# A change to a kernel

A Trainium2 kernel in raw Bass. Each change is traced through the code before it is run; then its result is given, and at the end why.

## The inputs

From the reference program:

~~~python
kernel_name = 'mk_xattn_ffn_d2_seqx_r8_3eaf5f'
~~~

The reference program's inputs, by name, type and shape:

~~~text
x: float32 [32, 56, 128]
ctx_1024: float32 [32, 1500, 128]
mask_1x1xSxS2_ik0: int32 [1, 1, 56, 1500]
mask_1x1xSxS2_bk0: bool [1, 1, 56, 1500]
L0_xattn_Wq: float32 [128, 128]
L0_xattn_bq: float32 [128]
L0_xattn_Wk: float32 [128, 128]
L0_xattn_bk: float32 [128]
L0_xattn_Wv: float32 [128, 128]
L0_xattn_bv: float32 [128]
L0_xattn_Wo: float32 [128, 128]
L0_xattn_bo: float32 [128]
L0_ffn_gate_w: bfloat16 [32, 128]
L0_ffn_bias: float32 [32]
L0_ffn_W1: bfloat16 [32, 128, 64]
L0_ffn_W3: bfloat16 [32, 128, 64]
L0_ffn_W2: bfloat16 [32, 64, 128]
L0_ffn_sw1: bfloat16 [64, 128]
L0_ffn_sw3: bfloat16 [64, 128]
L0_ffn_sw2: bfloat16 [128, 64]
L1_xattn_Wq: float32 [128, 128]
L1_xattn_bq: float32 [128]
L1_xattn_Wk: float32 [128, 128]
L1_xattn_bk: float32 [128]
L1_xattn_Wv: float32 [128, 128]
L1_xattn_bv: float32 [128]
L1_xattn_Wo: float32 [128, 128]
L1_xattn_bo: float32 [128]
L1_ffn_Wr: float32 [128, 8]
L1_ffn_br: float32 [8]
L1_ffn_W1: float32 [8, 128, 256]
L1_ffn_b1: float32 [8, 256]
L1_ffn_W2: float32 [8, 256, 128]
L1_ffn_b2: float32 [8, 128]
~~~

## The kernel

This version passes the check below. Parts that the changes do not touch are left out, as marked.

~~~python
from contextlib import ExitStack
import concourse.bass as bass
from concourse import mybir
ALU = mybir.AluOpType
ACT = mybir.ActivationFunctionType
AX = mybir.AxisListType
F32 = mybir.dt.float32
BF16 = mybir.dt.bfloat16
I32 = mybir.dt.int32
U32 = mybir.dt.uint32
U8 = mybir.dt.uint8
P = 128
NB = 32
S = 56
D = 128
H = 16
DH = D // H
SK = 1500
KT = 12
KP = SK // KT
HALF = 64
NS = NB // 2
HP = H // 2
HQ = HP * S
VW = DH + 1
# ... lines 26 to 34 left out
E0, I0, TOPK, CAP = 32, 64, 4, 2 * 512 * 4 // 32
E1, F1 = 8, 256
# ... lines 37 to 39 left out
def above_zero(eng, sem, value):
    if isinstance(value, int) and value <= 0:
        return
    eng.wait_ge(sem, value)
def wait_apart(dve, T, sem, value):
    above_zero(dve, sem, value)
    dve.memset(T.carrier[:, :], 0.0)
def constants_and_loads(nc, ctx, A, T):
    sem = lambda n: ctx.enter_context(nc.semaphore(n))
    zeroed, loaded, made = sem("tiles_zeroed"), sem("inputs_loaded"), sem("constants_made")
    T.n_loads = 0
    with nc.Block() as block:
        @block.sync
        def _(sp):
# ... lines 54 to 73 left out
            sp.wait_ge(zeroed, 8)
            for par in range(2):
                rows = slice(HALF * par, HALF * par + S)
# ... lines 77 to 85 left out
            with nc.allow_non_contiguous_dma(reason="expert weights, once"):
                load(T.w1[0][:, 0:16, :].rearrange("p u (j i) -> p (u j) i", j=2),
                     A["L0_ffn_W1"].rearrange("e d i -> d e i"))
                load(T.w3[:, 0:16, :].rearrange("p u (j i) -> p (u j) i", j=2),
                     A["L0_ffn_W3"].rearrange("e d i -> d e i"))
                load(T.w2[0][:, 0:16, :], A["L0_ffn_W2"].rearrange("(u j) i d -> (j i) u d", j=2))
                load(T.b1[:, :, 0], A["L1_ffn_b1"].rearrange("e (a f) -> f (e a)", a=2))
            sp.wait_ge(loaded, 16 * T.n_loads)
# ... lines 94 to 107 stand in the diff
        def _(pool):
            n = [0]
            def made_by(ins):
                ins.then_inc(made, 1)
                n[0] += 1
                pool.wait_ge(made, n[0])
            def one_where_zero(tile, base, pattern, mult=1):
                made_by(pool.memset(tile, 0.0))
                made_by(pool.affine_select(out=tile, in_=tile, compare_op=ALU.not_equal, fill=1.0,
                                           base=base, pattern=pattern, channel_multiplier=mult))
            one_where_zero(T.ident[:, :], 0, [[-1, P]])
            one_where_zero(T.ident_b[:, :], 0, [[-1, P]])
            made_by(pool.memset(T.headmask[:, :], 1.0))
            made_by(pool.affine_select(out=T.headmask[:, :], in_=T.headmask[:, :], compare_op=ALU.is_ge,
                                       fill=0.0, base=0, pattern=[[-DH, H]], channel_multiplier=1))
            made_by(pool.affine_select(out=T.headmask[:, :], in_=T.headmask[:, :], compare_op=ALU.is_ge,
                                       fill=0.0, base=DH - 1, pattern=[[DH, H]], channel_multiplier=-1))
            for j in range(4):
                first = VW * j + DH if j < 3 else DH
                one_where_zero(T.densel[:, j, :], -first, [[-32, 4], [0, 32]])
# ... lines 128 to 135 stand in the diff
            made_by(pool.iota(T.iota_i[:, :], pattern=[[1, E0]], base=0, channel_multiplier=0))
            made_by(pool.tensor_copy(T.iota_f[:, :], T.iota_i[:, :]))
            made_by(pool.memset(T.turn[:, :], 0.0))
            made_by(pool.memset(T.rowvalid[:, :], 0.0))
            for par in range(2):
                pool.memset(T.idq[:, :], 0.0) if par == 0 else None
                made_by(pool.memset(T.rowvalid[HALF * par:HALF * par + S, :], 1.0))
            made_by(pool.tensor_tensor(T.idq[:, :], T.ident[:, 0:S], T.ident[:, HALF:HALF + S], ALU.add))
def prepare(nc, ctx, A, T):
    sem = lambda n: ctx.enter_context(nc.semaphore(n))
    turned, masks_made, step = sem("weights_turned"), sem("masks_made"), sem("prepare_step")
    big = [T.psum[:, b, :] for b in range(8)]
    with nc.Block() as block:
        @block.tensor
        def _(pe):
# ... lines 151 to 165 left out
            ins.then_inc(turned, 1)
        @block.vector
        def _(dve):
            n = [0]
            def after(ins):
                ins.then_inc(step, 1)
                n[0] += 1
                dve.wait_ge(step, n[0])
# ... lines 174 to 211 left out
            dve.wait_ge(turned, 1)
# ... lines 213 to 224 left out
def normalise(nc, ctx, T, name, weights=None):
    sem = lambda n: ctx.enter_context(nc.semaphore(f"{name}_{n}"))
    stats_done, moments_done, std_done, xn_done = sem("stats"), sem("moments"), sem("std"), sem("xn")
    step, turned, copied = sem("step"), sem("turned"), sem("copied")
    loaded = None if weights is None else sem("loaded")
    with nc.Block() as block:
# ... lines 231 to 240 left out
        def _(dve):
# ... lines 242 to 245 left out
            dve.wait_ge(moments_done, NS)
            dve.tensor_scalar(T.var[:, :], T.moments[:, :, 1], EPS, None, ALU.add).then_inc(step, 1)
            dve.wait_ge(std_done, 1)
            dve.reciprocal(T.rstd[:, :, 0], T.std[:, :]).then_inc(step, 1)
            dve.wait_ge(step, 2)
            with dve.Fori(0, NS) as i:
                dve.tensor_scalar(T.xn[:, i, :], T.x[:, i, :], T.moments[:, i, 0:1], T.rstd[:, i, :],
                                  ALU.subtract, ALU.mult).then_inc(xn_done, 1)
        @block.scalar
        def _(act):
            act.wait_ge(step, 1)
            act.activation(T.std[:, :], T.var[:, :], ACT.Sqrt).then_inc(std_done, 1)
            for b in range(4):
                act.wait_ge(turned, b + 1)
                act.activation(T.xT[:, 4 * b:4 * b + 4, :].rearrange("p i t -> p (i t)"),
                               T.psum[:, b, :], ACT.Copy).then_inc(copied, 1)
        @block.tensor
        def _(pe):
            for i in range(NS):
                pe.wait_ge(xn_done, i + 1)
                ins = pe.transpose(T.psum[:, i // 4, P * (i % 4):P * (i % 4) + P], T.xn[:, i, :], T.ident[:, :])
                if i % 4 == 3:
                    ins.then_inc(turned, 1)
def queries(nc, ctx, T, layer):
    sem = lambda n: ctx.enter_context(nc.semaphore(f"q{layer}_{n}"))
    projected, done = sem("projected"), sem("done")
    with nc.Block() as block:
# ... lines 273 to 284 left out
        def _(dve):
            dve.tensor_tensor(T.x[:, :, :], T.x[:, :, :],
                              T.bo[:, layer, :].unsqueeze(1).to_broadcast([P, NS, D]), ALU.add).then_inc(done, 1)
def attention(nc, ctx, A, T, layer):
    sem = lambda n: ctx.enter_context(nc.semaphore(f"a{layer}_{n}"))
# ... lines 290 to 293 left out
    qs_up, qs_parts, qs_taken, qs_ready = sem("qs_up"), sem("qs_parts"), sem("qs_taken"), sem("qs_ready")
    k_ready, k_copied = sem("k_ready"), sem("k_copied")
    v_ready, v_copied = sem("v_ready"), sem("v_copied")
    g_ready, g_copied, mv_ready, mv_copied = sem("g_ready"), sem("g_copied"), sem("mv_ready"), sem("mv_copied")
    q_ready = sem("q_ready")
    first_ready, max_taken = sem("first_ready"), sem("max_taken")
    negm_ready, earg_ready, shift_ready, emask_ready, de_ready = sem("negm_ready"), sem("earg_ready"), sem("shift_ready"), sem("emask_ready"), sem("de_ready")
# ... lines 301 to 304 left out
    bank = [T.psum[:, j, :] for j in range(3)]
# ... lines 306 to 317 left out
    def after(i, par):
        return (i, 1) if par == 0 else (i + 1, 0)
    with nc.Block() as block:
        @block.sync
        def _(sp):
# ... lines 323 to 331 left out
            def step(i, par, first, last):
# ... lines 333 to 341 left out
        def _(pe):
# ... lines 343 to 364 left out
            def masked_values(n, to):
                pe.wait_ge(g_copied, n + 1)
                pe.matmul(bank[to][:, 0:D], T.gt[:, :], wv, start=True, stop=True).then_inc(mv_ready, 1)
# ... lines 368 to 373 left out
            def first_pass(n, p):
                if p == 0:
                    pe.wait_ge(k_copied, 3 * n + 3)
                    pe.wait_ge(q_ready, n + 1)
                else:
                    pe.wait_ge(max_taken, 8 * n + p)
                for j in range(3):
                    ins = pe.matmul(T.psum[:, j, 0:CHUNK], T.qbf[:, p].rearrange("k a q -> k (a q)"),
                                    T.kpart[0][:, CHUNK * j:CHUNK * j + CHUNK], start=True, stop=True)
                ins.then_inc(first_ready, 1)
            def prepare_next(n, i, par, t, late):
                if t == 0 and not late:
                    turn(i, par, 0, 1)
                    turn(i, par, 1, 2)
                if t == 1 and not late:
                    above_zero(pe, recip_ready, n - 1)
                    turn(i, par, 2, 0)
                    keys(n, 0, 1)
                    keys(n, 1, 2)
                if t == 2 and late:
                    pe.wait_ge(ctxT_copied, 3 * n + 3)
                    pe.wait_ge(k_copied, 3 * n + 1)
                    keys(n, 2, 1)
                    pe.wait_ge(k_copied, 3 * n + 2)
                    values(0, 2)
                if t == 3 and not late:
                    above_zero(pe, x_added, n - 1)
                    values(1, 0)
                    pe.wait_ge(k_copied, 3 * n + 3)
                    values(2, 1)
# ... lines 404 to 424 stand in the diff
                    for g in (2 * a, 2 * a + 1):
                        dst = scores_ps[t % 2][0:KP, a, 4 * S * (g % 2):4 * S * (g % 2) + 4 * S]
                        k = T.ks[:, par, g, KP * t:KP * t + KP]
                        pe.matmul(dst, k, T.qa[par][:, g].rearrange("r h q -> r (h q)"), start=(g % 2 == 0),
# ... lines 429 to 434 stand in the diff
                ins.then_inc(scores_ready, 1)
            def weigh(values_of, weights, start, stop):
                for g in range(4):
# ... lines 438 to 445 left out
            def weigh_tile(b, par, t):
                pe.wait_ge(probs_ready, KT * b + t + 1)
                if t == 0:
                    above_zero(pe, sums_copied, b)
                weigh(lambda c: T.v[par][0:KP, t, c:c + 32], T.probs[t % 3][0:KP, :], t == 0, False)\
                    .then_inc(probs_used, 1)
            def weigh_masked(b, par):
                pe.wait_ge(de_ready, 2 * (b + 1))
                weigh(lambda c: T.mv9[par][:, c:c + 32], T.de[par][:, :, :].rearrange("r h q -> r (h q)"),
# ... lines 455 to 461 stand in the diff
                ins.then_inc(den_ready, 1)
            def project(b, i, par):
                pe.wait_ge(attn_ready, b + 1)
                rows = slice(HALF * par, HALF * par + S)
                for j in range(4):
# ... lines 467 to 473 stand in the diff
            def step(i, par, first, last):
                b = 2 * i + par
# ... lines 476 to 495 stand in the diff
                        else:
                            pe.wait_ge(recip_ready, b)
                        project(b - 1, *((i, 0) if par else (i - 1, 1)))
                    if not last:
                        prepare_next(b + 1, ni, npar, t, True)
# ... lines 501 to 507 stand in the diff
                    project(b, i, par)
            steps(pe, step)
        @block.scalar
        def _(act):
            def copy_turned(n, j, src):
                if j == 0:
                    above_zero(act, v_ready, 3 * n)
                act.wait_ge(ctxT_ready, 3 * n + j + 1)
                act.activation(T.ctxT[:, CHUNK * j:CHUNK * j + CHUNK], bank[src][:, 0:CHUNK], ACT.Copy)\
                   .then_inc(ctxT_copied, 1)
            def copy_keys(n, par, j, src):
# ... lines 519 to 522 left out
                above_zero(act, first_ready, 8 * n)
                above_zero(act, stacked, STACKED * n)
                act.activation(T.kpart[0][:, CHUNK * j:CHUNK * j + CHUNK], bank[src][:, 0:CHUNK], ACT.Identity,
                               bias=T.bk[:, layer:layer + 1]).then_inc(k_copied, 1)
            def prepare_next(n, par, t):
                if t == 0:
                    copy_turned(n, 0, 1)
                    copy_turned(n, 1, 2)
                if t == 1:
                    copy_turned(n, 2, 0)
                    copy_keys(n, par, 0, 1)
# ... lines 534 to 540 stand in the diff
            for t in range(KT):
                prepare_next(0, 0, t)
            def copy_sums(b):
                act.wait_ge(sums_ready, b + 1)
                above_zero(act, attn_ready, b)
                act.activation(T.sums[:, :], sums_ps, ACT.Copy).then_inc(sums_copied, 1)
            def step(i, par, first, last):
# ... lines 548 to 559 stand in the diff
                    copy_sums(b)
            steps(act, step)
        @block.vector
        def _(dve):
            def prepare_next(n, par):
                v4 = T.v[par][:, :, 0:H * VW].rearrange("k t (h d) -> k t h d", d=VW)
                for j, src in ((0, 2), (1, 0), (2, 1)):
                    dve.wait_ge(v_ready, 3 * n + j + 1)
                    dve.tensor_tensor(v4[0:KP, 4 * j:4 * j + 4, :, 0:DH],
                                      bank[src][0:KP, :].rearrange("k (t h d) -> k t h d", t=4, h=H),
                                      T.bv[0:KP, layer, :].rearrange("k (h d) -> k h d", d=DH).unsqueeze(1)
                                      .to_broadcast([KP, 4, H, DH]), ALU.add).then_inc(v_copied, 1)
                dve.wait_ge(g_ready, n + 1)
                dve.tensor_copy(T.gt[:, 0:S], bank[2][:, 0:S])
                dve.tensor_copy(T.gt[:, HALF:HALF + S], bank[2][:, 0:S]).then_inc(g_copied, 1)
                dve.wait_ge(mv_ready, n + 1)
                dve.tensor_tensor(T.mv9[par][:, 0:H * VW].rearrange("q (h d) -> q h d", d=VW)[:, :, 0:DH],
                                  bank[0][:, 0:D].rearrange("q (h d) -> q h d", d=DH),
                                  T.countbv[:, layer, :].rearrange("q (h d) -> q h d", d=DH), ALU.add)\
                   .then_inc(mv_copied, 1)
# ... lines 580 to 584 left out
                dve.tensor_tensor(T.qleft[:, :], up, T.qa_rows[:, :], ALU.subtract).then_inc(qs_taken, 1)
                dve.wait_ge(qs_taken, n + 1)
# ... lines 587 to 593 left out
                for p in range(HP):
                    wait_apart(dve, T, first_ready, 8 * n + p + 1)
                    dve.tensor_tensor_reduce(out=T.junk[:, :].rearrange("q (j k) -> q j k", j=3), in0=three,
                                             in1=T.hide[:, layer, :].rearrange("q (j k) -> q j k", j=3),
                                             scale=1.0, scalar=NONE, op0=ALU.add, op1=ALU.max,
                                             accum_out=T.rowmax[:, p:p + 1]).then_inc(max_taken, 1)
                dve.wait_ge(max_taken, 8 * n + 8)
                above_zero(dve, de_ready, 2 * n)
                dve.tensor_scalar(T.negm[:, :], T.rowmax[:, :], T.floor[:, layer:layer + 1], -1.0,
                                  ALU.max, ALU.mult).then_inc(negm_ready, 1)
# ... lines 604 to 606 left out
                for a in range(2):
                    rows = slice(HALF * a, HALF * a + S)
                    dve.tensor_tensor(T.mvr[par][rows, a, :, :],
                                       T.idq[rows, :].unsqueeze(1).to_broadcast([S, HP, S]),
                                       T.negm[rows, :].unsqueeze(2).to_broadcast([S, HP, S]), ALU.mult)\
                        .then_inc(shift_ready, 1)
                above_zero(dve, sums_ready, n - 1)
                dve.wait_ge(emask_ready, n + 1)
                for a in range(2):
                    rows = slice(HALF * a, HALF * a + S)
# ... lines 617 to 620 left out
            def divide(b):
# ... lines 622 to 624 left out
                dve.tensor_tensor(T.attn[:, :], T.sums[:, :], T.recip[:, :], ALU.mult).then_inc(attn_ready, 1)
            def add_to_x(b, i, par):
                rows = slice(HALF * par, HALF * par + S)
# ... lines 628 to 634 left out
            def step(i, par, first, last):
# ... lines 636 to 646 left out
        def _(pool):
            def prepare_next(n, i, par):
                above_zero(pool, first_ready, 8 * n)
                above_zero(pool, scores_ready, KT * (n - 1))
                pool.tensor_tensor(T.turn[:, :], T.turn[:, :], T.turn[:, :], ALU.mult)
                q = T.qT[:, i, HALF * par:HALF * par + S]
                for a in range(2):
                    ins = pool.tensor_tensor(T.qbf[:, :, a, 0:S], q.unsqueeze(1).to_broadcast([P, HP, S]),
                                             T.headmask[:, HP * a:HP * a + HP].unsqueeze(2).to_broadcast([P, HP, S]),
                                             ALU.mult)
                ins.then_inc(q_ready, 1)
                for j in range(3):
                    cols = slice(CHUNK * j, CHUNK * j + CHUNK)
                    pool.wait_ge(k_copied, 3 * n + j + 1)
                    above_zero(pool, stacked, STACKED * n)
                    pool.tensor_tensor(T.kpart[1][:, cols], T.kf[:, cols], T.kpart[0][:, cols], ALU.subtract)\
                        .then_inc(step_split, 1)
                    pool.wait_ge(step_split, 6 * n + 2 * j + 1)
                    pool.tensor_tensor(T.kf[:, cols], T.kf[:, cols], T.kpart[0][:, cols], ALU.subtract)\
                        .then_inc(step_split, 1)
                    pool.wait_ge(step_split, 6 * n + 2 * j + 2)
                    pool.tensor_tensor(T.kpart[2][:, cols], T.kf[:, cols], T.kpart[1][:, cols], ALU.subtract)\
                        .then_inc(split, 1)
                pool.wait_ge(qs_parts, 4 * n + 4)
                for dst, rows, top in ((T.qa[par], T.qa_rows, P), (T.qb[par], T.qb_rows, 2 * GR)):
                    pool.tensor_tensor(dst[0:top, :, :, :],
                                       rows[0:top, :].rearrange("r (g q) -> r g q", q=S).unsqueeze(2)
                                       .to_broadcast([top, NG, 4, S]),
                                       T.groupmask[0:top, :].unsqueeze(1).unsqueeze(3)
                                       .to_broadcast([top, NG, 4, S]), ALU.mult).then_inc(qs_ready, 1)
            prepare_next(0, 0, 0)
            def step(i, par, first, last):
# ... lines 679 to 684 stand in the diff
        sem("logits"), sem("scored"), sem("step"), sem("chosen"), sem("counted"), sem("gated"), sem("turned"))
    top_done, idx_done = sem("top"), sem("idx")
    flat = lambda t: t.rearrange("p i e -> p (i e)")
    with nc.Block() as block:
        @block.tensor
        def _(pe):
            for i in range(NS):
                ins = pe.matmul(T.psum[:, 0, E0 * i:E0 * i + E0], T.xT[:, i, :], T.gw[:, :], start=True, stop=True)
            ins.then_inc(logits, 1)
            pe.wait_ge(chosen, 1)
            pe.matmul(T.psum[:, 1, :], T.earlier[:, :], flat(T.sel_b[:, :, :]), start=True, stop=True)
            pe.matmul(T.psum[:, 2, :], T.ones_b[:, :], flat(T.sel_b[:, :, :]), start=True, stop=True)\
# ... lines 697 to 712 stand in the diff
            def after(ins):
                ins.then_inc(step, 1)
                n[0] += 1
                dve.wait_ge(step, n[0])
            dve.wait_ge(scored, 1)
            after(dve.tensor_tensor(T.biased[:, :, :], T.score[:, :, :],
                                    T.ebias[:, :].unsqueeze(1).to_broadcast([P, NS, E0]), ALU.add))
            for i in range(NS):
# ... lines 721 to 723 left out
            dve.wait_ge(idx_done, NS)
# ... lines 725 to 731 left out
            dve.tensor_scalar(T.sel_b[:, :, :], T.sel[:, :, :], T.rowvalid[:, 0:1], None, ALU.mult)\
               .then_inc(chosen, 1)
            after(dve.tensor_tensor(T.gate[:, :, :], T.score[:, :, :], T.sel[:, :, :], ALU.mult))
            after(dve.tensor_reduce(T.wsum[:, :], T.gate[:, :, :], AX.X, ALU.add))
            after(dve.tensor_scalar(T.wsum[:, :], T.wsum[:, :], 1e-12, None, ALU.max))
            after(dve.reciprocal(T.wsum[:, :], T.wsum[:, :]))
            after(dve.tensor_tensor(T.gate[:, :, :], T.gate[:, :, :],
                                    T.wsum[:, :].unsqueeze(2).to_broadcast([P, NS, E0]), ALU.mult))
            dve.wait_ge(counted, 1)
            after(dve.memset(T.before[:, 0, :], 0.0))
            for i in range(1, NS):
                after(dve.tensor_tensor(T.before[:, i, :], T.before[:, i - 1, :],
# ... lines 744 to 750 stand in the diff
        sem("logits"), sem("shifted"), sem("expd"), sem("step"), sem("gated"), sem("turned"))
    top_done, idx_done = sem("top"), sem("idx")
    lg = T.score[:, :, 0:E1]
    with nc.Block() as block:
        @block.tensor
        def _(pe):
            for i in range(NS):
                ins = pe.matmul(T.psum[:, 0, E1 * i:E1 * i + E1], T.xT[:, i, :], T.wr[:, :], start=True, stop=True)
# ... lines 759 to 765 stand in the diff
        def _(act):
            act.wait_ge(shifted, 1)
            act.activation(T.biased[:, :, 0:E1], lg, ACT.Exp).then_inc(expd, 1)
            act.wait_ge(turned, 1)
            for b in range(4):
                act.activation(T.gateT[0:E1, P * 4 * b:P * 4 * b + 4 * P], T.psum[0:E1, 4 + b, :], ACT.Copy)
        @block.vector
        def _(dve):
            n = [0]
            def after(ins):
                ins.then_inc(step, 1)
                n[0] += 1
                dve.wait_ge(step, n[0])
            dve.wait_ge(logits, 1)
            after(dve.tensor_tensor(lg, T.psum[:, 0, 0:NS * E1].rearrange("p (i e) -> p i e", e=E1),
                                    T.br[:, :].unsqueeze(1).to_broadcast([P, NS, E1]), ALU.add))
            after(dve.tensor_reduce(T.wsum[:, :], lg, AX.X, ALU.max))
            dve.tensor_tensor(lg, lg, T.wsum[:, :].unsqueeze(2).to_broadcast([P, NS, E1]), ALU.subtract)\
               .then_inc(shifted, 1)
            dve.wait_ge(expd, 1)
            for i in range(NS):
                dve.max(T.top[:, i, :], T.biased[:, i, 0:E1]).then_inc(top_done, 1)
                dve.wait_ge(top_done, i + 1)
                dve.max_index(T.idx[:, i, :], T.top[:, i, :], T.biased[:, i, 0:E1]).then_inc(idx_done, 1)
            dve.wait_ge(idx_done, NS)
            after(dve.tensor_copy(T.idx_f[:, :, :], T.idx[:, :, :]))
            after(dve.tensor_reduce(T.wsum[:, :], T.biased[:, :, 0:E1], AX.X, ALU.add))
            after(dve.reciprocal(T.wsum[:, :], T.wsum[:, :]))
            after(dve.tensor_tensor(T.wsum[:, :], T.wsum[:, :], T.top[:, :, 0], ALU.mult))
# ... lines 795 to 801 stand in the diff
    act_done, prod_done, gated, down_done = sem("act_done"), sem("prod_done"), sem("gated"), sem("down_done")
    y_copied, y_turned = sem("y_copied"), sem("y_turned")
    units = 17 if layer == 0 else 16
# ... lines 805 to 810 stand in the diff
        unit(0, 0)
        with eng.Fori(0, 7) as k:
            unit(2 * k + 1, 1)
            unit(2 * k + 2, 0)
        for u in range(15, units):
            unit(u, u % 2)
    with nc.Block() as block:
        @block.tensor
        def _(pe):
            def down(u, par, c, first, last):
                m = 4 * u + c
                pe.wait_ge(gated, m + 1)
                pe.matmul(T.psum[:, c, 0:N], W2[par][:, :], T.hid[c % 2][:, :], start=first,
                          stop=last, skip_group_check=True).then_inc(down_done, 1)
            def unit(u, par, first, with_prev):
                pe.wait_ge(staged, u + 1)
                for c in range(TOKC):
                    m = 4 * u + c
                    hb = [T.psum[:, 4 + (per * c + k) % 4, 0:N] for k in range(per)]
                    if layer == 0:
                        above_zero(pe, gated, m - 1)
# ... lines 832 to 844 stand in the diff
                        down(u - 1, 1 - par, 3, False, False)
            unit(0, 0, True, False)
            down(0, 0, 3, True, False)
            with pe.Fori(0, 7) as k:
                unit(2 * k + 1, 1, False, False)
                unit(2 * k + 2, 0, False, True)
                down(2 * k + 2, 0, 3, False, False)
            for u in range(15, units):
                unit(u, u % 2, False, u > 15)
            down(units - 1, (units - 1) % 2, 3, False, True)
            if layer == 1:
                for c in range(TOKC):
                    ins = pe.matmul(T.psum[:, c, 0:N], T.b2[0:E1, :], chunk(gateT, c, E1), start=False,
                                    stop=True, skip_group_check=True)
                ins.then_inc(down_done, 1)
            pe.wait_ge(y_copied, TOKC)
            for i in range(NS):
                ins = pe.transpose(T.psum[:, 4 + i // 4, P * (i % 4):P * (i % 4) + P], T.xT[:, i, :], T.ident[:, :])
            ins.then_inc(y_turned, 1)
        @block.scalar
        def _(act):
            def unit(u, par):
# ... lines 867 to 873 stand in the diff
                    else:
                        act.activation(T.acted[c % 2][:, :], src, ACT.Gelu, bias=T.b1_now[par][:, :]).then_inc(act_done, 1)
            run(act, unit)
            act.wait_ge(down_done, 4 * units + layer)
            for c in range(TOKC):
                act.activation(chunk(T.xT, c), T.psum[:, c, 0:N].rearrange("p (i q) -> p i q", q=S), ACT.Copy)\
                   .then_inc(y_copied, 1)
# ... lines 881 to 887 stand in the diff
                    copies.insert(0, (T.b1_now, T.b1))
                above_zero(dve, down_done, 4 * (u - 1))
                for dst, src in copies:
                    ins = dve.tensor_scalar(dst[par][:, :], src[:, u, :], 1.0, None, ALU.mult)
                ins.then_inc(staged, 1)
            stage(0, 0)
            def unit(u, par):
                for c in range(TOKC):
                    m = 4 * u + c
                    if c == 2 and not (isinstance(u, int) and u == units - 1):
                        stage(u + 1, 1 - par)
                    dve.wait_ge(act_done, m + 1)
# ... lines 900 to 905 stand in the diff
                    dve.wait_ge(gate_ready, m + 1)
                    above_zero(dve, down_done, m - 1)
                    dve.tensor_tensor(T.hid[c % 2][:, :], T.prod[c % 2][:, :] if layer == 0 else T.acted[c % 2][:, :],
                                      T.psum[:, 4 + (per * c + per - 1) % 4, 0:N], ALU.mult).then_inc(gated, 1)
            run(dve, unit)
            dve.wait_ge(y_turned, 1)
            for b in range(4):
                dve.tensor_tensor(T.x[:, 4 * b:4 * b + 4, :], T.x[:, 4 * b:4 * b + 4, :],
                                  T.psum[:, 4 + b, :].rearrange("p (i d) -> p i d", d=D), ALU.add)
def cross_attention_ffn_kernel(nc, A, out):
    with ExitStack() as ctx:
        def sb(name, shape, dt=F32):
            return ctx.enter_context(nc.sbuf_tensor(name, shape, dt))
        T = Tiles()
        T.psum = ctx.enter_context(nc.psum_tensor("psum", [P, 8, 512], F32))
        T.masked = [-173.0 * 2.0 ** 59, 1e-9]
        T.x = sb("x_rows", [P, NS, D])
        T.xn = sb("xn", [P, NS, D])
        T.xT = sb("xT", [P, NS, P])
        T.qT = T.xn
        T.w_t = sb("w_t", [P, 2, 3, D])
        T.bq, T.bk = sb("bq", [P, 2]), sb("bk", [P, 2])
        T.bv, T.bo = sb("bv", [P, 2, D]), sb("bo", [P, 2, D])
        T.wo = sb("wo", [P, 2, 4, D])
        T.gw_in, T.gw = sb("gw_in", [E0, D], BF16), sb("gw", [P, E0])
        T.sw1_in, T.sw3_in = sb("sw1_in", [I0, D], BF16), sb("sw3_in", [I0, D], BF16)
        T.sw2_in = sb("sw2_in", [D, I0], BF16)
        T.ebias, T.wr, T.br = sb("ebias", [P, E0]), sb("wr", [P, E1]), sb("br", [P, E1])
        T.b1, T.b2 = sb("b1", [P, 16, 1]), sb("b2", [E1, D])
# ... lines 935 to 941 stand in the diff
        T.earlier, T.ones_b = sb("earlier", [P, P], BF16), sb("ones_b", [P, P], BF16)
        T.iota_i, T.iota_f, T.rowvalid = sb("iota_i", [P, E0], I32), sb("iota_f", [P, E0]), sb("rowvalid", [P, 1])
        T.idq = sb("idq", [P, S])
        T.hide = sb("hide", [P, 2, SK], BF16)
        T.mkT = sb("mkT", [P, 2, KT, S])
        T.shiftw = sb("shiftw", [P, 2, 2, SK], BF16)
        T.count, T.floor, T.tmp1 = sb("count", [P, 2]), sb("floor", [P, 2]), sb("tmp1", [P, 1])
        T.countbv = sb("countbv", [P, 2, D])
        T.stats, T.moments = sb("stats", [P, NS, 6]), sb("moments", [P, NS, 2])
        T.var, T.std, T.rstd = sb("var", [P, NS]), sb("std", [P, NS]), sb("rstd", [P, NS, 1])
        T.ctx = [sb(f"ctx{k}", [P, KT, D]) for k in range(2)]
        T.mask0 = T.ctx[0][:].rearrange("p t d -> p (t d)")[:, 0:SK].bitcast(I32)
        T.mask1 = T.ctx[1][:].rearrange("p t d -> p (t d)")[:, 0:SK // 4].bitcast(I32)
        T.ctxT = sb("ctxT", [P, SK])
        T.kf = sb("k_full", [P, SK])
        T.ks = sb("k_stacked", [P, 2, NG, SK], BF16)
        T.stackq, T.groupmask = sb("stackq", [P, NG, P]), sb("groupmask", [P, NG])
        T.qa_rows, T.qb_rows = sb("qa_rows", [P, NG * S], BF16), sb("qb_rows", [P, NG * S], BF16)
        T.qleft = sb("q_left", [P, NG * S])
        T.mk = T.kf[:, :].bitcast(BF16).rearrange("p (l k) -> p l k", l=2)
        T.kpart = [sb(f"k_part{k}", [P, SK], BF16) for k in range(3)]
        T.v = [sb(f"v{k}", [P, KT, VCOLS]) for k in range(2)]
        T.probs = [sb(f"probs{k}", [P, H * S]) for k in range(3)]
        T.w_in = T.probs[0][:, 0:6 * D].rearrange("p (l k n) -> p l k n", l=2, k=3)
        T.woa = T.probs[1][:, 0:4 * D].rearrange("p (j n) -> p j n", j=4)
        T.wo_in = T.probs[2][:, 0:D]
        T.qa = [sb(f"q_stacked_a{k}", [P, NG, 4, S], BF16) for k in range(2)]
        T.qb = [sb(f"q_stacked_b{k}", [P, NG, 4, S], BF16) for k in range(2)]
        T.qbf = sb("qbf", [P, HP, 2, HALF], BF16)
        T.mvr = [sb(f"shift_rows{k}", [P, 2, HP, S], BF16) for k in range(2)]
        T.de = [sb(f"masked_weights{k}", [P, H, S]) for k in range(2)]
        T.mv9 = [sb(f"masked_values{k}", [P, VCOLS]) for k in range(2)]
        T.gt = sb("masked_ctx", [P, P])
        T.junk = sb("junk", [P, SK], BF16)
# ... lines 976 to 986 stand in the diff
        T.gate = T.probs[2][:, 0:512].rearrange("p (i e) -> p i e", e=E0)
# ... lines 988 to 993 stand in the diff
        T.idx_f = T.attn[:, 0:NS * 8].rearrange("p (i e) -> p i e", e=8)
        T.wsum = sb("wsum", [P, NS])
        N = 8 * S
        T.acted = [T.ctxT[:, N * k:N * k + N] for k in range(2)]
        T.prod = [T.ctxT[:, 2 * N:3 * N], flat_k[0][:, 0:N]]
        T.hid = [T.kf[:, 512:512 + N], T.kf[:, 512 + N:512 + 2 * N]]
        T.carrier, T.turn = sb("carrier", [P, 1]), sb("turn", [P, 1])
# ... lines 1001 to 1043 left out
~~~

## The check

Each version is built for the chip and then run in the instruction-level simulator with its race detector on. The run must end, and the outputs must be finite and agree with the reference within bounds. A version can fail by a data race, a semaphore race, a deadlock, NaN or inf, wrong values, a read of memory that it has not written, or a refusal by the build. The simulator fills memory that was never written with NaN and refuses most reads of bytes that still belong to an earlier tile.

## Change 1, to the kernel above

~~~diff
--- before.py
+++ after.py
@@ -94,14 +94,13 @@
         @block.vector
         def _(dve):
             for tile, value in ((T.x, 0.0), (T.mask0, 1), (T.mask1, 0), (T.wo, 0.0), (T.w1[0], 0.0),
-                                (T.w3, 0.0), (T.w2[0], 0.0), (T.gateT, 0.0)):
+                                (T.w3, 0.0), (T.w2[0], 0.0), (T.mv9[0], 0.0)):
                 dve.memset(tile[:], value).then_inc(zeroed, 1)
-            for tile in (T.v[0], T.v[1], T.mv9[0], T.mv9[1], T.gt, T.mvr[0], T.mvr[1],
+            for tile in (T.v[0], T.v[1], T.mv9[1], T.gt, T.mvr[0], T.mvr[1],
                          T.de[0], T.de[1], T.qbf, T.woa):
                 dve.memset(tile[:], 0.0).then_inc(zeroed, 1)
             dve.memset(T.ones_b[:], 1.0)
-            dve.wait_ge(zeroed, 19)
-            dve.memset(T.gateT[32:64, :], 1.0)
+            dve.wait_ge(zeroed, 18)
             for v in T.v:
                 dve.memset(v[:, :, 0:H * VW].rearrange("p t (h d) -> p t h d", d=VW)[:, :, :, DH:VW], 1.0)
         @block.gpsimd
@@ -128,8 +127,11 @@
             one_where_zero(T.stackq[:, :, :], 0, [[-GR, NG], [0, NG], [-1, GR]])
             made_by(pool.memset(T.qb[0][:, :, :, :], 0.0))
             made_by(pool.memset(T.qb[1][:, :, :, :], 0.0))
-            one_where_zero(T.pick[0][:, :, :], 0, [[-2, 17], [-1, 2], [0, 64]])
-            one_where_zero(T.pick[1][:, :, :], 0, [[-1, 8], [0, 2], [0, P]])
+            for tile, pattern in ((T.pick[0], [[-2, 16], [-1, 2], [0, 64]]), (T.pick[1], [[-1, 8], [0, 2], [0, P]])):
+                made_by(pool.memset(tile[:, :, :], 0.0))
+                for r in range(3):
+                    made_by(pool.affine_select(out=tile[:, :, :], in_=tile[:, :, :], compare_op=ALU.not_equal,
+                                               fill=1.0, base=-E0 * r, pattern=pattern, channel_multiplier=1))
             made_by(pool.memset(T.earlier[:, :], 1.0))
             made_by(pool.affine_select(out=T.earlier[:, :], in_=T.earlier[:, :], compare_op=ALU.is_gt,
                                        fill=0.0, base=0, pattern=[[1, P]], channel_multiplier=-1))
@@ -404,21 +406,22 @@
                 if t == 3 and late:
                     pe.wait_ge(v_copied, 3 * n + 1)
                     masked_context(par, 2)
-                if t == 4 and late:
+                if t == 4 and not late:
                     pe.wait_ge(v_copied, 3 * n + 2)
                     masked_values(n, 0)
                     pe.wait_ge(v_copied, 3 * n + 3)
                     stack_queries(i, par, 1)
-                if 5 <= t < 9:
-                    if t == 5 and not late:
-                        pe.wait_ge(qs_taken, n + 1)
-                        pe.wait_ge(mv_copied, n + 1)
-                    first_pass(n, 2 * (t - 5) + late)
+                if t == 5 and not late:
+                    pe.wait_ge(qs_taken, n + 1)
+                    pe.wait_ge(mv_copied, n + 1)
+                if t >= 5 and not late:
+                    first_pass(n, t - 5)
+                if t == KT - 1 and late:
+                    first_pass(n, HP - 1)
             def scores(b, i, par, t):
                 if t == 0:
                     pe.wait_ge(stacked, STACKED * (b + 1))
                     pe.wait_ge(qs_ready, 2 * (b + 1))
-                    pe.wait_ge(shift_ready, 2 * (b + 1))
                 m = KT * b + t
                 above_zero(pe, probs_ready, m - 1)
                 for a in range(2):
@@ -429,6 +432,10 @@
                                   stop=False, skip_group_check=True)
                         pe.matmul(dst, k, T.qb[par][:, g].rearrange("r h q -> r (h q)"), start=False,
                                   stop=False, skip_group_check=True)
+            def shift(b, par, t):
+                if t == 0:
+                    pe.wait_ge(shift_ready, 2 * (b + 1))
+                for a in range(2):
                     ins = pe.matmul(scores_ps[t % 2][0:KP, a, :], T.shiftw[:, layer, a, KP * t:KP * t + KP],
                                     T.mvr[par][:, a].rearrange("r p q -> r (p q)"), start=False, stop=True,
                                     skip_group_check=True)
@@ -455,7 +462,6 @@
                       False, True).then_inc(sums_ready, 1)
             def denominators(b):
                 pe.wait_ge(sums_copied, b + 1)
-                pe.wait_ge(max_taken, 8 * (b + 2)) if b_not_last[0] else None
                 for j in range(4):
                     ins = pe.matmul(bank[0][:, S * j:S * j + S], T.densel[:, j, :], T.sums[:, S * j:S * j + S],
                                     start=True, stop=True)
@@ -467,7 +473,6 @@
                     ins = pe.matmul(bank[0][rows, 0:D], T.attn[:, S * j:S * j + S], T.wo[:, layer, j, :],
                                     start=(j == 0), stop=(j == 3))
                 ins.then_inc(out_ready, 1)
-            b_not_last = [True]
             for t in range(KT):
                 for late in (False, True):
                     prepare_next(0, 0, 0, t, late)
@@ -476,20 +481,21 @@
                 ni, npar = after(i, par)
                 for t in range(KT):
                     scores(b, i, par, t)
-                    if t == 0:
-                        pe.wait_ge(max_taken, 8 * (b + 1))
                     if t > 0:
+                        shift(b, par, t)
                         if not last:
                             prepare_next(b + 1, ni, npar, t, False)
                         weigh_tile(b, par, t - 1)
-                    elif not first:
-                        weigh_tile(b - 1, 1 - par, KT - 1)
-                        weigh_masked(b - 1, 1 - par)
+                    else:
+                        if not first:
+                            weigh_tile(b - 1, 1 - par, KT - 1)
+                            weigh_masked(b - 1, 1 - par)
+                        pe.wait_ge(max_taken, 8 * (b + 1))
                         if not last:
                             prepare_next(b + 1, ni, npar, t, False)
-                        denominators(b - 1)
-                    elif not last:
-                        prepare_next(b + 1, ni, npar, t, False)
+                        shift(b, par, t)
+                        if not first:
+                            denominators(b - 1)
                     if t == 2 and not first:
                         if not last:
                             pe.wait_ge(ctxT_copied, 3 * (b + 1) + 3)
@@ -501,7 +507,6 @@
                 if last:
                     weigh_tile(b, par, KT - 1)
                     weigh_masked(b, par)
-                    b_not_last[0] = False
                     pe.wait_ge(x_added, b)
                     denominators(b)
                     pe.wait_ge(recip_ready, b + 1)
@@ -534,7 +539,7 @@
                     copy_keys(n, par, 1, 2)
                 if t == 2:
                     copy_keys(n, par, 2, 1)
-                if t == 9:
+                if t == KT - 1:
                     act.wait_ge(earg_ready, n + 1)
                     above_zero(act, de_ready, 2 * n)
                     act.activation(T.emask[:, :], T.earg[:, :], ACT.Exp).then_inc(emask_ready, 1)
@@ -548,12 +553,12 @@
                 b = 2 * i + par
                 for t in range(KT):
                     m = KT * b + t
+                    if t == 0 and not first:
+                        copy_sums(b - 1)
                     act.wait_ge(scores_ready, m + 1)
                     above_zero(act, probs_used, m - 2)
                     act.activation(T.probs[t % 3][0:KP, :].rearrange("k (a c) -> k a c", a=2),
                                    scores_ps[t % 2][0:KP], ACT.Exp).then_inc(probs_ready, 1)
-                    if t == 0 and not first:
-                        copy_sums(b - 1)
                     if not last:
                         prepare_next(b + 1, 1 - par, t)
                 if last:
@@ -679,6 +684,17 @@
                 if not last:
                     prepare_next(2 * i + par + 1, *after(i, par))
             steps(pool, step)
+def part_gates(eng, T, step, count):
+    gates = T.psum[:, 4:8, :].rearrange("p b n -> p (b n)")
+    for rows, left in ((3 * E0, gates), (2 * E0, T.gate_left), (E0, T.gate_left)):
+        eng.tensor_copy(T.gate_parts[0:rows, :], left[0:rows, :]).then_inc(step, 1)
+        count += 1
+        eng.wait_ge(step, count)
+        if rows > E0:
+            eng.tensor_tensor(T.gate_left[0:rows - E0, :], left[0:rows - E0, :], T.gate_parts[0:rows - E0, :],
+                              ALU.subtract).then_inc(step, 1)
+            count += 1
+            eng.wait_ge(step, count)
 def gates0(nc, ctx, T):
     sem = lambda n: ctx.enter_context(nc.semaphore(f"g0_{n}"))
     logits, scored, step, chosen, counted, gated, turned = (
@@ -697,16 +713,13 @@
               .then_inc(counted, 1)
             pe.wait_ge(gated, 1)
             for i in range(NS):
-                ins = pe.transpose(T.psum[0:E0, 4 + i // 4, P * (i % 4):P * (i % 4) + P], T.gate[:, i, :],
+                ins = pe.transpose(T.psum[0:3 * E0, 4 + i // 4, P * (i % 4):P * (i % 4) + P], T.gate3[:, i, :],
                                    T.ident[:, :])
             ins.then_inc(turned, 1)
         @block.scalar
         def _(act):
             act.wait_ge(logits, 1)
             act.activation(flat(T.score[:, :, :]), T.psum[:, 0, :], ACT.Sigmoid).then_inc(scored, 1)
-            act.wait_ge(turned, 1)
-            for b in range(4):
-                act.activation(T.gateT[0:E0, P * 4 * b:P * 4 * b + 4 * P], T.psum[0:E0, 4 + b, :], ACT.Copy)
         @block.vector
         def _(dve):
             n = [0]
@@ -744,7 +757,12 @@
                                         T.psum[:, 2, E0 * (i - 1):E0 * i], ALU.add))
             after(dve.tensor_tensor(flat(T.before[:, :, :]), flat(T.before[:, :, :]), T.psum[:, 1, :], ALU.add))
             after(dve.tensor_scalar(T.before[:, :, :], T.before[:, :, :], float(CAP), None, ALU.is_lt))
-            dve.tensor_tensor(T.gate[:, :, :], T.gate[:, :, :], T.before[:, :, :], ALU.mult).then_inc(gated, 1)
+            gate3 = T.gate3[:, :, :].rearrange("p i (r e) -> p i r e", e=E0)
+            for r in range(3):
+                ins = dve.tensor_tensor(gate3[:, :, r, :], T.gate[:, :, :], T.before[:, :, :], ALU.mult)
+            ins.then_inc(gated, 1)
+            dve.wait_ge(turned, 1)
+            part_gates(dve, T, step, n[0])
 def gates1(nc, ctx, T):
     sem = lambda n: ctx.enter_context(nc.semaphore(f"g1_{n}"))
     logits, shifted, expd, step, gated, turned = (
@@ -759,7 +777,7 @@
             ins.then_inc(logits, 1)
             pe.wait_ge(gated, 1)
             for i in range(NS):
-                ins = pe.transpose(T.psum[0:E1, 4 + i // 4, P * (i % 4):P * (i % 4) + P], T.gate[:, i, 0:E1],
+                ins = pe.transpose(T.psum[0:3 * E0, 4 + i // 4, P * (i % 4):P * (i % 4) + P], T.gate3[:, i, :],
                                    T.ident[:, :])
             ins.then_inc(turned, 1)
         @block.scalar
@@ -795,7 +813,16 @@
             after(dve.tensor_tensor(T.hot[:, :, 0:E1], T.iota_f[:, 0:E1].unsqueeze(1).to_broadcast([P, NS, E1]),
                                     T.idx_f[:, :, 0:1].to_broadcast([P, NS, E1]), ALU.is_equal))
             dve.tensor_tensor(T.gate[:, :, 0:E1], T.hot[:, :, 0:E1],
-                              T.wsum[:, :].unsqueeze(2).to_broadcast([P, NS, E1]), ALU.mult).then_inc(gated, 1)
+                              T.wsum[:, :].unsqueeze(2).to_broadcast([P, NS, E1]), ALU.mult).then_inc(step, 1)
+            n[0] += 1
+            dve.wait_ge(step, n[0])
+            after(dve.memset(T.gate3[:, :, :], 0.0))
+            gate3 = T.gate3[:, :, :].rearrange("p i (r e) -> p i r e", e=E0)
+            for r in range(3):
+                ins = dve.tensor_copy(gate3[:, :, r, 0:E1], T.gate[:, :, 0:E1])
+            ins.then_inc(gated, 1)
+            dve.wait_ge(turned, 1)
+            part_gates(dve, T, step, n[0])
 def experts(nc, ctx, T, layer):
     sem = lambda n: ctx.enter_context(nc.semaphore(f"e{layer}_{n}"))
     staged, up_ready, side_ready, gate_ready = sem("staged"), sem("up_ready"), sem("side_ready"), sem("gate_ready")
@@ -805,6 +832,7 @@
     per = 3 if layer == 0 else 2
     chunk = lambda t, c, rows=P: t[0:rows, 4 * c:4 * c + 4, :].rearrange("p i (b q) -> p (i b) q", b=2)[:, :, 0:S]
     gateT = T.gateT[:, :].rearrange("p (i q) -> p i q", q=P)
+    parts = T.gate_parts[:, :].rearrange("p (i q) -> p i q", q=P)
     N = 8 * S
     W1, W3, W2, PK = T.stage
     def run(eng, unit):
@@ -832,13 +860,22 @@
                         pe.matmul(hb[0], W1[par][:, :], chunk(T.xT, c), start=True, stop=True).then_inc(up_ready, 1)
                         above_zero(pe, act_done, m)
                         pe.matmul(hb[1], W3[par][:, :], chunk(T.xT, c), start=True, stop=True).then_inc(side_ready, 1)
+                        if isinstance(u, int) and u == 16:
+                            if c > 0:
+                                down(u, par, c - 1, first, False)
+                            elif with_prev:
+                                down(u - 1, 1 - par, 3, False, False)
+                            continue
                         above_zero(pe, prod_done, m)
-                        pe.matmul(hb[2], PK[par][:, :], chunk(gateT, c), start=True, stop=True).then_inc(gate_ready, 1)
+                        if not (isinstance(u, int) and u == 16):
+                            pe.matmul(hb[2], PK[par][0:3 * E0, :], chunk(parts, c, 3 * E0), start=True, stop=True)\
+                              .then_inc(gate_ready, 1)
                     else:
                         above_zero(pe, act_done, m - 1)
                         pe.matmul(hb[0], W1[par][:, :], chunk(T.xT, c), start=True, stop=True).then_inc(up_ready, 1)
                         above_zero(pe, gated, m - 1)
-                        pe.matmul(hb[1], PK[par][:, :], chunk(gateT, c), start=True, stop=True).then_inc(gate_ready, 1)
+                        pe.matmul(hb[1], PK[par][0:3 * E0, :], chunk(parts, c, 3 * E0), start=True, stop=True)\
+                          .then_inc(gate_ready, 1)
                     if c > 0:
                         down(u, par, c - 1, first, False)
                     elif with_prev:
@@ -867,7 +904,8 @@
                 for c in range(TOKC):
                     m = 4 * u + c
                     act.wait_ge(up_ready, m + 1)
-                    above_zero(act, prod_done if layer == 0 else gated, m - 1)
+                    above_zero(act, prod_done if layer == 0 and not (isinstance(u, int) and u == 16 and c > 1)
+                               else gated, m - 1)
                     src = T.psum[:, 4 + (per * c) % 4, 0:N]
                     if layer == 0:
                         act.activation(T.acted[c % 2][:, :], src, ACT.Silu).then_inc(act_done, 1)
@@ -881,7 +919,9 @@
         @block.vector
         def _(dve):
             def stage(u, par):
-                copies = [(W1, T.w1[layer]), (PK, T.pick[layer]), (W2, T.w2[layer])]
+                copies = [(W1, T.w1[layer]), (W2, T.w2[layer])]
+                if not (isinstance(u, int) and u == 16):
+                    copies.insert(0, (PK, T.pick[layer]))
                 if layer == 0:
                     copies.insert(0, (W3, T.w3))
                 else:
@@ -900,6 +940,11 @@
                     if layer == 0:
                         dve.wait_ge(side_ready, m + 1)
                         above_zero(dve, gated, m - 1)
+                        if isinstance(u, int) and u == 16:
+                            above_zero(dve, down_done, m - 1)
+                            dve.tensor_tensor(T.hid[c % 2][:, :], T.acted[c % 2][:, :],
+                                              T.psum[:, 4 + (per * c + 1) % 4, 0:N], ALU.mult).then_inc(gated, 1)
+                            continue
                         dve.tensor_tensor(T.prod[c % 2][:, :], T.acted[c % 2][:, :], T.psum[:, 4 + (per * c + 1) % 4, 0:N],
                                           ALU.mult).then_inc(prod_done, 1)
                         dve.wait_ge(prod_done, m + 1)
@@ -935,7 +980,7 @@
         T.w1 = [sb("w1_0", [P, 17, P], BF16)]
         T.w3 = sb("w3", [P, 17, P], BF16)
         T.w2 = [sb("w2_0", [P, 17, D], BF16)]
-        T.pick = [sb("pick_0", [P, 17, P], BF16), sb("pick_1", [P, 16, P], BF16)]
+        T.pick = [sb("pick_0", [P, 16, P], BF16), sb("pick_1", [P, 16, P], BF16)]
         T.b1_now = [sb(f"b1_now{k}", [P, 1]) for k in range(2)]
         T.ident, T.ident_b = sb("ident", [P, P]), sb("ident_b", [P, P], BF16)
         T.headmask, T.densel = sb("headmask", [P, H]), sb("densel", [P, 4, P])
@@ -976,11 +1021,12 @@
         T.rowmax, T.negm, T.emask = sb("rowmax", [P, HP]), sb("negm", [P, HP], BF16), sb("emask", [P, HP])
         T.earg = sb("earg", [P, HP])
         T.sums, T.recip, T.attn = sb("sums", [P, 4 * S]), sb("recip", [P, 4 * S]), sb("attn", [P, 4 * S])
-        T.gateT = sb("gateT", [P, NS * P])
+        T.gateT = sb("gateT", [E1, NS * P])
         ks = T.ks[:, :, :, :].rearrange("p b g k -> p (b g k)").bitcast(F32)
         T.w1.append(ks[:, 0:16 * P].rearrange("p (u f) -> p u f", f=P))
         T.w2.append(ks[:, 16 * P:32 * P].rearrange("p (u f) -> p u f", f=P))
         T.stage = [[ks[:, (32 + 2 * n + k) * P:(33 + 2 * n + k) * P] for k in range(2)] for n in range(4)]
+        T.stage[3] = [tile.bitcast(BF16)[:, 0:P] for tile in T.stage[3]]
         flat_k = [T.kf, ks[:, 40 * P:40 * P + 864]]
         T.sel = T.probs[0][:, 0:512].rearrange("p (i e) -> p i e", e=E0)
         T.hot = T.probs[1][:, 0:512].rearrange("p (i e) -> p i e", e=E0)
@@ -988,6 +1034,9 @@
         T.score = flat_k[0][:, 0:512].rearrange("p (i e) -> p i e", e=E0)
         T.biased = flat_k[0][:, 512:1024].rearrange("p (i e) -> p i e", e=E0)
         T.before = flat_k[1][:, 0:512].rearrange("p (i e) -> p i e", e=E0)
+        T.gate3 = T.ctx[0][:, :, :].rearrange("p t d -> p (t d)").rearrange("p (i e) -> p i e", e=3 * E0)
+        T.gate_parts = T.ctx[1][:, :, :].rearrange("p t d -> p (t d)").bitcast(BF16)[:, 0:NS * P]
+        T.gate_left = T.xn[:, :, :].rearrange("p i d -> p (i d)")
         T.sel_b = T.qa[0][:, :, :, :].rearrange("p g h q -> p (g h q)")[:, 0:512].rearrange("p (i e) -> p i e", e=E0)
         T.top = T.sums[:, 0:NS * 8].rearrange("p (i e) -> p i e", e=8)
         T.idx = T.recip[:, 0:NS * 8].bitcast(U32).rearrange("p (i e) -> p i e", e=8)
~~~

### Trace

1. Hunks in order.
- Loads: `T.gateT` leaves the zero list and `T.mv9[0]` enters it; the count goes from 19 to 18; the ones in gateT rows 32:64 are gone.
- Pool constants: both `T.pick` tiles get three diagonals, at rows 0, 32 and 64.
- PE attention: first passes move to t=5..11, `masked_values` moves to not-late, `scores` is split into `scores` and `shift`, and the `max_taken` wait moves.
- ACT attention: emask at t=11, and `copy_sums` before the first Exp.
- New `part_gates`: `gate_parts`, `gate_left`, PSUM banks 4..7.
- gates0: the ACT copy is removed, `gate3` is transposed, and DVE splits the result.
- gates1: same on DVE, while the ACT copy to `gateT` stays.
- experts: the gate matmul is bf16 with K=96; unit 16 has no gate, no prod and no PK staging.
- Tiles: pick_0 has 16 units, gateT has 8 rows, PK stage is a bf16 view; gate3, gate_parts and gate_left alias ctx[0], ctx[1] and xn.

2. Zero counts. The first tuple has 8 tiles. The second has v0, v1, mv9[1], gt, mvr0, mvr1, de0, de1, qbf, woa = 10. The total of 18 matches `dve.wait_ge(zeroed, 18)`. `sp.wait_ge(zeroed, 8)` still covers the eight leading memsets.

3. Pick patterns. For pick[0], fill happens where channel - 32r - 2u - j = 0, with u 0..15 and j 0..1, so expert e sits at rows e, 32+e and 64+e. The pattern size 16*2*64 = 2048 equals 16*128. For pick[1], 8*2*128 = 2048 and rows e, 32+e, 64+e for e<8. `made_by` waits after every write. Sound.

4. Does PE order in attention dead-lock at the start of block b? PE does `scores(b,..,0)`, then `weigh_tile(b-1,11)`, which needs probs_ready 12b. ACT reaches that from scores_ready 12b, posted by shift(b-1,11). `weigh_masked(b-1)` needs de_ready 2b and posts sums_ready b. ACT then runs `copy_sums(b-1)`, needing sums_ready b and attn_ready b-1, before its wait on scores_ready 12b+1. PE needs max_taken 8(b+1), then shift_ready 2(b+1); DVE posts those shifts before its wait on emask_ready. `denominators(b-1)` comes last and needs sums_copied b, already obtainable. The printed lines hold no cycle. The waits inside `turn` and DVE's `step` are left out.

5. Are banks 0..2 free when reused? first_pass p = t-5 for t=5..11 gives 0..6, and p=7 comes at t=11 late, so 8 in all. `pe.wait_ge(max_taken, 8 * (b + 1))` stands before the new turns and before denominators write bank 0. The removed wait in `denominators(b-1)` had the value 8(b+1), the same number. `masked_values(n, 0)` keeps v_copied 3n+2, and `stack_queries` keeps 3n+3. The t=5 pass waits qs_taken and mv_copied.

6. Does the later shift lose the score sum? Scores leave both halves of a bank with has_written bits set, and shift uses `start=False`. Between them PE writes other banks, so no `first_mm` clears these bits. scores_ready is posted only by shift, so Exp cannot read a partial score. DVE's rewrite of mvr[par] for n follows max_taken 8n+8, which follows first_pass(n,7), issued after every shift of n-1 and n-2. Closed by PE's program order of MATMULs.

7. ACT emask at t=11: earg_ready for n needs first_pass(n,7). PE issues it after weigh_tile(b,10), which needs probs_ready 12b+11, already posted. No cycle. emask reuse is held by de_ready 2n.

8. Split arithmetic. Trip 1: parts[0:96] = bf16(gate), left[0:64] = gate - parts. Trip 2: parts[0:64] = bf16(left), left[0:32] = left - parts. Trip 3: parts[0:32] = bf16(left). Rows 64..95 hold high, 32..63 middle and 0..31 low, and the pick sums the three. Each step waits its own count, starting at `n[0]`. gate3 is 16*96 = 1536 fp32, exactly ctx[0]; parts needs 2048 bf16 of 3072. In gates0 all 96 columns are written; in gates1 the memset covers them. One PSUM input per VectorE instruction is legal.

9. Experts unit 16 (m=64..67). hb[0]/hb[1] banks by c: 4/5, 7/4, 6/7, 5/6. c=0: bank 4 was the gate bank of m=62, and gated >= 63 covers it; bank 5 was ACT's at m=63, and act_done >= 64 covers it. c=3: bank 5 was hb[1] of m=64, and gated >= 66 covers it; bank 6 was ACT's at m=66, and act_done >= 67 covers it. acted reuse: c<2 waits prod_done 63 and 64, which unit 15 reaches; c>1 waits gated. down_done still totals 68. PK bf16 against bf16 parts, 96 rows, start partition 0: legal. gateT's only remaining reader is `chunk(gateT, c, E1)` in layer 1, written in gates1.

10. The engines that read banks 4..7 after the transposes. In gates0 only DVE does, the ACT copy being removed. In gates1 ACT keeps
`act.wait_ge(turned, 1)` and `T.psum[0:E1, 4 + b, :]` for b=0..3, while DVE now has `dve.wait_ge(turned, 1)` and `part_gates(...)`, whose first instruction is `eng.tensor_copy(T.gate_parts[0:rows, :], left[0:rows, :])` with `left` = banks 4..7, rows 0:96. Does anything order the two? ACT posts nothing after `turned`, and DVE's `step` increments are waited by DVE alone. Both start on the same turned value, at bank 4, quadrant 0. DVE then reads the same banks again in the 64-row subtract. The Trainium skill's PSUM page says two different engines on one bank and quadrant at once collide, ScalarE read with VectorE read included, with an error and mostly wrong data. ACT's copy of 512 columns and DVE's of 2048 begin together, so the overlap is practically unavoidable. No line closes this.

11. Weighing. Attention reordering, unit 16, the split and the aliases trace clean on the printed lines. The one open place is the ACT and DVE reads of banks 4..7 in gates1, unordered on every schedule. Both are reads, so stored values do not depend on order; the finding stands as a PSUM bank conflict, and a detector that ignores read pairs would let it by. The forecast is a PSUM bank conflict in gates1.

Verdict before the run: it fails with a data race (chance of passing: 45 in 100).

### Result

The version failed with a data race.

~~~text
PsumBankConflict: PSUM bank conflict (core 0): Activation READ(psum) and the earlier DVE READ(psum) both use PSUM bank 4, partitions 0-31, and nothing orders them: the earlier instruction is DVE instruction #3499 and engine Activation is only synchronized with DVE instructions through #3498.
Prior Instruction I-9359 : DVE TensorCopy wait:S[g1_turned]>=1 out=[dt.bfloat16@ctx1_set:[[3072, 96], [1, 2048]]] in=[dt.float32@psum_set+2048:[[4096, 96], [1, 2048]]]  update:S[g1_step]++1
Current Instruction I-9279 : ACT Activation wait:S[g1_turned]>=1 out=[dt.float32@gateT_set:[[2048, 8], [1, 512]]] in=[dt.float32@psum_set+2048:[[4096, 8], [1, 512]], 0, 1, 0] func=ActivationFunctionType.Copy 
~~~

## Trying a fix

Step 10 found this. Prior I-9359 is the first `part_gates` copy, reading banks 4 to 7 on DVE; current I-9279 is ACT's first `gateT` copy, reading bank 4. Both wait only for `g1_turned` at 1. A count from ACT's four copies must hold DVE back.

~~~diff
--- before.py
+++ after.py
@@ -787,5 +787,6 @@
             act.wait_ge(turned, 1)
             for b in range(4):
-                act.activation(T.gateT[0:E1, P * 4 * b:P * 4 * b + 4 * P], T.psum[0:E1, 4 + b, :], ACT.Copy)
+                act.activation(T.gateT[0:E1, P * 4 * b:P * 4 * b + 4 * P], T.psum[0:E1, 4 + b, :], ACT.Copy)\
+                   .then_inc(expd, 1)
         @block.vector
         def _(dve):
@@ -823,4 +824,5 @@
             ins.then_inc(gated, 1)
             dve.wait_ge(turned, 1)
+            dve.wait_ge(expd, 5)
             part_gates(dve, T, step, n[0])
 def experts(nc, ctx, T, layer):
~~~

`expd` reaches 5 from one Exp and four copies, so DVE reads the banks only after ACT. The copies follow `turned`, hence `gated`, hence DVE's earlier wait for `expd` at 1, so that wait cannot race with them. ACT needs nothing from `part_gates`, so no cycle arises. The run had already reached layer 1's gates; its experts, the final values and their accuracy remain the untested risk. Chance of passing: 90 in 100.

The patched version passed the check.

The run confirms that ordering ACT's four copies before `part_gates` closes the conflict and that the outputs agree; the patched version was not run on a chip. It cures the fault, giving up the overlap of those copies with the split. The cause's "must hold DVE back" is too strong: ACT waiting for DVE's last read of the banks would also supply an order. `gates0` needs no mend.

## Why change 1 failed

The rule comes from the message and the Trainium skill's PSUM page: two engines on one bank and quadrant conflict, read against read included. Before the change the same ACT lines were safe, because ACT was then the only reader of those banks in `gates1`. A chip would be harmed if the reads overlap: that page records error 1004 and mostly wrong data for colliding reads. Not run on a chip.

The trace in hindsight. The forecast was right, and by the real cause; step 10 decided it and holds. The result settles the doubt in step 11 about "a detector that ignores read pairs": this one reports them. Steps 4, 5 and 6 rest partly on left-out lines such as `turn`, DVE's `step` and the definition of `scores_ps`; the patched version's pass supports them in the simulator, since it keeps those hunks.

To carry over. When a change gives a second engine a PSUM access, list every other engine's accesses to the same bank and quadrant, whichever semaphores they wait on, and require an order even between two reads. A shared semaphore that starts both engines is no order between them. When such an old reader is dropped in one function, check whether its twin still has it.
